# A change to a kernel

A Trainium2 kernel in raw Bass. Each change is traced through the code before it is run; then its result is given, and at the end why.

## The inputs

From the reference program:

~~~python
kernel_name = 'mk_xattn_seq_d1_seqx_r4_64a91f'
~~~

The reference program's inputs, by name, type and shape:

~~~text
x: float32 [16, 112, 320]
ctx_2048: float32 [16, 375, 512]
fside_S_0: float32 [112]
L0_xattn_W_q: float32 [320, 320]
L0_xattn_W_k: float32 [512, 320]
L0_xattn_W_v: float32 [512, 320]
L0_xattn_W_k_ip: float32 [512, 320]
L0_xattn_W_v_ip: float32 [512, 320]
L0_xattn_W_out: float32 [320, 320]
L0_xattn_b_out: float32 [320]
~~~

## The kernel

This version passes the check below. Parts that the changes do not touch are left out, as marked.

~~~python
import concourse.bass as bass
from concourse import mybir
from concourse.alu_op_type import AluOpType as ALU
from contextlib import ExitStack
F32 = mybir.dt.float32
F16 = mybir.dt.float16
ACT = mybir.ActivationFunctionType
AX = mybir.AxisListType
B, S, C = 16, 112, 320
T, E = 375, 512
NIP = 4
TX = T - NIP
H = 20
DH = C // H
P = 128
EC = E // P
CC = (C + P - 1) // P
CR = C - (CC - 1) * P
TC = P
NT = 3
TROWS = [min(TC, TX - i * TC) for i in range(NT)]
NG = C // 32
HH = H // 2
VW = DH + 1 + NIP
OW = HH * 2 * VW
EPS = 1e-12
SEM_SCALE = 0.5
W_UP = 64.0
G_DOWN = 1.0 / 64.0
Q_SCALE = DH ** -0.5
NM = 10
PIECE_Q, PIECES_K, PIECES_V, PIECES_G = 0, (1, 2, 3), (5, 7, 9), (4, 6, 8)
PIECE_TURN_G = PIECES_G[-1]
START_ORDER = (*PIECES_G, PIECE_Q, *PIECES_K, *PIECES_V)
TURNED_G = 160
G_DIAG = 384
NL = 4
MAKE_STEP = {0: (0, 0, 2), **{2 * k - 1 + half: (k, half, half + 1) for k in range(1, NM) for half in range(2)}}
TAKE_STEP = {2 * k + 1: k for k in range(NM)}
NX = EC + 1
PIECES_TEXT, PIECE_X = tuple(range(EC)), EC
SPLIT_STEP = {2: 0, 4: 1, 6: 2, 8: 3, 10: 4}
POOL_PIECES = (0, 1, 2, 3, PIECE_X)
DVE_PIECES = tuple(k for k in range(NX) if k not in POOL_PIECES)
NF = 4
FINISH_STEP = {12: 0, 14: 1, 16: 2, 18: 3}
LAST_FINISH_STEP = {13: 0, 15: 1, 17: 2, 19: 3}
HI_SLOTS = LO_SLOTS = 4
VAL_LATER = 2
AHEAD_VALS_STEP, AHEAD_NORM_STEPS, AHEAD_POW_STEPS = 13, (14, 15, 16, 17), (18, 19)
VALS_STEP, POW_STEPS, EXP_STEP = 2, (5, 6), 9
SOFT_AT = {(3, 1): 0, (3, 2): 1, (4, 0): 2, (4, 1): 3,
           (7, 2): 4, (8, 0): 5, (8, 1): 6, (8, 2): 7, (9, 0): 8, (9, 1): 9,
           (10, 1): 10, (10, 2): 11, (11, 0): 12}
SOFT_LATER = 1
SOFT = len(SOFT_AT)
SOFT_NORMS, SOFT_ARGS = 4, 10
TEXT_OUT_STEP = 8
K_IP_STEP, RESIDUAL_STEP = 1, 11
POWS = len(AHEAD_POW_STEPS) + len(POW_STEPS)
POW_HEADS = H // POWS
AHEAD = 1 + SOFT_NORMS
Q_STACK_STEP, K_STACK_STEP, LOAD_X_STEP = 2, 8, 17
VIP_AT = {(0, 1): 2, (0, 16): 3, (0, 17): 3, (0, 18): 3, (0, 19): 3, (1, 0): 1, (1, 1): 3, (1, 7): 1, (1, 9): 1}
S_PAD = P
T_PAD = NT * P
def place(a, k):
    return START_ORDER.index(k) if a.n == 0 else k
def channels(j):
    return P if j < CC - 1 else CR
class Batch:
    def __init__(self, n, odd, pair):
        self.n, self.odd, self.pair = n, odd, pair
    def next(self):
        return Batch(self.n + 1, 1 - self.odd, self.pair + self.odd)
    def last(self):
        return Batch(self.n - 1, 1 - self.odd, self.pair - (1 - self.odd))
def build(nc, x, x_t, ctx_t, ip, ip_t, mask, w_q, w_k, w_v, w_k_ip, w_v_ip, w_out, b_out, out):
    scratch = nc.dram_tensor("v_ip_scratch", (B * NIP, C), F32, kind="Internal").ap()
    stack = ExitStack()
    with stack:
        def sb(name, shape, dt=F32):
            return stack.enter_context(nc.sbuf_tensor(name, shape, dt))
        def ps(name, shape):
            return stack.enter_context(nc.psum_tensor(name, shape, F32))
        def sem(name):
            return stack.enter_context(nc.semaphore(name))
# ... lines 88 to 123 left out
        k_hi = sb("k_hi", [P, CC, T], F16)
        k_lo = sb("k_lo", [P, CC, T], F16)
        q_hi = sb("q_hi", [P, CC, 2, S_PAD], F16)
        q_lo = sb("q_lo", [P, CC, 2, S_PAD], F16)
        k_st = [sb(f"k_st{i}", [P, NG, T], F16) for i in range(2)]
        q_st = [sb(f"q_st{i}", [P, NG, 2, S_PAD], F16) for i in range(2)]
        gram_hi = [sb(f"gram_hi{i}", [TC, NT, TX], F16) for i in range(2)]
        gram_lo = [sb(f"gram_lo{i}", [TC, NT, TX], F16) for i in range(2)]
        gram_2hi = sb("gram_2hi", [TC, 2, TX], F16)
        val = [sb(f"val{i}", [TC, NT, H, 2 * VW], F16) for i in range(2)]
        low = sb("low", [S, 4])
        prob = sb("prob", [S, 4, T])
        prob_hi = sb("prob_hi", [S, HI_SLOTS, T_PAD], F16)
        prob_lo = sb("prob_lo", [S, LO_SLOTS, T_PAD], F16)
        pT_hi = sb("pT_hi", [TC, HI_SLOTS, NT, S_PAD], F16)
        pT_lo = sb("pT_lo", [TC, LO_SLOTS, NT, S_PAD], F16)
        dual = sb("dual", [S, 2, TX])
        quad_junk = sb("quad_junk", [S, 2, TX])
        quad = [sb(f"quad{i}", [S, H]) for i in range(2)]
# ... lines 143 to 160 left out
        ps_val = ps("ps_val", [P, 512])
# ... lines 162 to 168 left out
        s_vip_out, s_vip_in = sem("s_vip_out"), sem("s_vip_in")
        s_kst = [sem(f"s_kst{i}") for i in range(2)]
        s_qst = [sem(f"s_qst{i}") for i in range(2)]
        s_store = sem("s_store")
        s_zero, s_const, s_qmask, s_wsplit_hi, s_wsplit_lo = (sem(n) for n in ("s_zero", "s_const", "s_qmask", "s_wsplit_hi", "s_wsplit_lo"))
        s_wk_last = sem("s_wk_last")
        s_pool_set, s_fill, s_ipsq, s_ipdiag = sem("s_pool_set"), sem("s_fill"), sem("s_ipsq"), sem("s_ipdiag")
        s_setup_pe, s_setup_ev = sem("s_setup_pe"), sem("s_setup_ev")
        s_prep, s_prep_hi, s_prep_lo, s_part_lo = sem("s_prep"), sem("s_prep_hi"), sem("s_prep_lo"), sem("s_part_lo")
        s_split_hi, s_split_lo, s_split_pool = sem("s_split_hi"), sem("s_split_lo"), sem("s_split_pool")
        s_xbias, s_kip = sem("s_xbias"), sem("s_kip")
        s_score, s_low, s_prob = sem("s_score"), sem("s_low"), sem("s_prob")
        s_ip_score = sem("s_ip_score")
        s_prob_hi, s_prob_lo, s_dual = sem("s_prob_hi"), sem("s_prob_lo"), sem("s_dual")
        s_pT, s_pT_hi = sem("s_pT"), sem("s_pT_hi")
        s_pT_lo = [sem(f"s_pT_lo{i}") for i in range(LO_SLOTS)]
        s_gram, s_val, s_quad, s_half = sem("s_gram"), sem("s_val"), sem("s_quad"), sem("s_half")
        s_ahead = sem("s_ahead")
        s_vals, s_chain, s_soft, s_rn = sem("s_vals"), sem("s_chain"), sem("s_soft"), sem("s_rn")
        s_fin_exp, s_attn_hi = sem("s_fin_exp"), sem("s_attn_hi")
        s_text_out, s_fin, s_fin_ev = sem("s_text_out"), sem("s_fin"), sem("s_fin_ev")
        SETUP_BANKS = (ps_prep[0], ps_gram[0], ps_gram[1])
        block = stack.enter_context(nc.Block())
        def reached(eng, s, value):
            if not (isinstance(value, int) and value <= 0):
                eng.wait_ge(s, value)
        def all_batches(body, tail):
            for n in range(B):
                body(Batch(n, n % 2, n // 2), n < B - 1, n < B - 2, n > 0)
            tail(Batch(B, 0, B // 2))
        def load_rows(eng, dst, src, s):
            eng.dma_start(dst[:, 0:CC - 1, 0:C], src[0:(CC - 1) * P, :].rearrange("(c p) n -> p c n", p=P)).then_inc(s, 16)
            eng.dma_start(dst[0:CR, CC - 1, 0:C], src[(CC - 1) * P:C, :]).then_inc(s, 16)
        def load_context_weight(eng, i):
            eng.dma_start(w_raw[:, :, i, :], (w_k, w_v, w_k_ip, w_v_ip)[i].rearrange("(c p) n -> p c n", p=P)).then_inc(s_w[i], 16)
        def restack(dst, srcs, terms):
            return [(dst[32 * term:32 * term + 32, q::4], srcs[term][32 * q:32 * q + 32, 0:len(range(q, NG, 4))])
                    for q in range(4) for term in terms]
        def q_restack(odd, terms):
            return restack(q_st[odd], (q_hi, q_hi, q_lo, q_lo), terms)
        def k_restack(odd, terms):
            return restack(k_st[odd], (k_hi, k_lo, k_hi, k_lo), terms)
        @block.sync
        def _(sp):
            def load_ctx(a):
                sp.wait_ge(s_split_hi, NX * (a.n - 1) + PIECES_TEXT[-1] + 1)
                sp.wait_ge(s_split_lo, len(DVE_PIECES) * a.n)
                sp.wait_ge(s_split_pool, len(POOL_PIECES) * a.n - 1)
                sp.dma_start(ctx_sb[:, :, :], ctx_t[a.n, :, :].rearrange("(c p) t -> p c t", p=P)).then_inc(s_ctx, 16)
            def load_xt(a):
                reached(sp, s_split_hi, NX * (a.n - 1))
                reached(sp, s_split_pool, len(POOL_PIECES) * (a.n - 1))
                sp.dma_start(xt_sb[a.odd][:, 0:CC - 1, :], x_t[a.n, 0:(CC - 1) * P, :].rearrange("(c p) s -> p c s", p=P)).then_inc(s_xt[a.odd], 16)
                sp.dma_start(xt_sb[a.odd][0:CR, CC - 1, :], x_t[a.n, (CC - 1) * P:C, :]).then_inc(s_xt[a.odd], 16)
            def load_x(a):
                reached(sp, s_xbias, a.n - 1)
                sp.dma_start(x_sb[a.odd][:, :], x[a.n, :, :]).then_inc(s_x[a.odd], 16)
            def stack_q(a, terms=range(4), part=slice(0, 16)):
                if part.start == 0:
                    reached(sp, s_score, H * (a.n - 1))
                    sp.wait_ge(s_prep_lo, NM * a.n + place(a, PIECE_Q) + 1)
                for dst, src in q_restack(a.odd, terms)[part]:
                    sp.dma_start(dst, src).then_inc(s_qst[a.odd], 16)
            def stack_k(a, terms=range(4), part=slice(0, 16)):
                if part.start == 0:
                    sp.wait_ge(s_prep_lo, NM * a.n + place(a, PIECES_K[-1]) + 1)
                    sp.wait_ge(s_kip, a.n + 1)
                for dst, src in k_restack(a.odd, terms)[part]:
                    sp.dma_start(dst, src).then_inc(s_kst[a.odd], 16)
            def turn_lo(b, h):
                g = H * b.n + h
                sp.wait_ge(s_prob_lo, g + 1)
                reached(sp, s_val, g + 1 - LO_SLOTS)
                sp.dma_start_transpose(pT_lo[:, h % LO_SLOTS, :, 0:S], prob_lo[:, h % LO_SLOTS, :]).then_inc(s_pT_lo[h % LO_SLOTS], 16)
            def bring_v_ip():
                sp.wait_ge(s_setup_ev, 4)
                sp.dma_start(scratch[:, :], vip_rows[:, :]).then_inc(s_vip_out, 16)
            def spread_v_ip(h0, h1):
                if h0 == 0:
                    sp.wait_ge(s_vip_out, 16)
                    sp.wait_ge(s_pool_set, 1)
                vip_view = scratch.rearrange("(n b) c -> n b c", n=NIP)
                for h in range(h0, h1):
                    sp.dma_start(vip_diag[h * NIP:(h + 1) * NIP, :, h * DH:(h + 1) * DH],
                                 vip_view[:, :, h * DH:(h + 1) * DH]).then_inc(s_vip_in, 16)
# ... lines 254 to 264 left out
            sp.dma_start(bias_sb[:, :], b_out.partition_broadcast(S)).then_inc(s_small, 16)
            sp.dma_start(mask_sb[:, :], mask.rearrange("(s a) -> s a", a=1)).then_inc(s_small, 16)
            sp.wait_ge(s_const, 3)
            stack_q(Batch(0, 0, 0), (0, 1))
            stack_k(Batch(0, 0, 0), (1,))
            load_rows(sp, wo_sb, w_out, s_wo)
            load_x(Batch(0, 0, 0))
            for h in range(2):
                turn_lo(Batch(0, 0, 0), h)
            def body(b, prepare, turning, finishing):
                for h in range(H):
                    if h + 2 < H:
                        turn_lo(b, h + 2)
                    elif prepare:
                        turn_lo(b.next(), h + 2 - H)
                    if turning and h == 0:
                        load_ctx(b.next().next())
                        load_xt(b.next().next())
                    if (b.n, h) == (0, 0):
                        bring_v_ip()
                    if (b.n, h) in VIP_AT:
                        done = sum(VIP_AT[at] for at in VIP_AT if at < (b.n, h))
                        spread_v_ip(done, done + VIP_AT[b.n, h])
                    if prepare and 0 <= h - Q_STACK_STEP < 8:
                        stack_q(b.next(), part=slice(2 * (h - Q_STACK_STEP), 2 * (h - Q_STACK_STEP) + 2))
                    if prepare and 0 <= h - K_STACK_STEP < 8:
                        stack_k(b.next(), part=slice(2 * (h - K_STACK_STEP), 2 * (h - K_STACK_STEP) + 2))
                    if prepare and h == LOAD_X_STEP:
                        load_x(b.next())
            all_batches(body, lambda b: None)
        @block.gpsimd
        def _(pool):
# ... lines 297 to 307 left out
            nc.gpsimd.affine_select(out=head_rows[:, :, :], in_=head_rows[:, :, :], compare_op=ALU.is_ge, fill=0.0,
                                    base=0, pattern=[[-DH, 2], [-2 * DH, 4]], channel_multiplier=1).then_inc(s_fill, 1)
            pool.wait_ge(s_fill, 2)
            nc.gpsimd.affine_select(out=head_rows[:, :, :], in_=head_rows[:, :, :], compare_op=ALU.is_ge, fill=0.0,
                                    base=DH - 1, pattern=[[DH, 2], [2 * DH, 4]], channel_multiplier=-1).then_inc(s_const, 1)
# ... lines 313 to 315 left out
                nc.gpsimd.memset(t_[:, :, :, S:S_PAD], 0.0)
            for t_ in (kip_hi, kip_lo):
                nc.gpsimd.memset(t_[:, CC - 1, :, :], 0.0)
            nc.gpsimd.memset(ident_16[:, :], 0.0).then_inc(s_fill, 1)
            pool.wait_ge(s_fill, 3)
            nc.gpsimd.affine_select(out=ident_16[:, :], in_=ident_16[:, :], compare_op=ALU.not_equal, fill=1.0,
                                    base=0, pattern=[[-1, P]], channel_multiplier=1).then_inc(s_const, 1)
            nc.gpsimd.memset(minus_half[:, :], -0.5)
            nc.gpsimd.memset(ones[:, :], 1.0)
            nc.gpsimd.memset(attn[:, C:CC * P], 0.0)
            nc.gpsimd.memset(prob_hi[:, :, TX:T_PAD], 0.0)
            nc.gpsimd.memset(prob_lo[:, :, TX:T_PAD], 0.0)
            for v in val:
                nc.gpsimd.memset(v[:, :, :, DH:DH + 1], 1.0)
                nc.gpsimd.memset(v[:, :, :, VW + DH:VW + DH + 1], 0.0)
            nc.gpsimd.memset(vip_diag[:, :, :], 0.0).then_inc(s_pool_set, 1)
            def residual(a):
                pool.wait_ge(s_x[a.odd], 16 * (a.pair + 1))
                reached(pool, s_fin_ev, NF * (a.n - 1))
                nc.gpsimd.tensor_tensor(x_bias[a.odd][:, :], x_sb[a.odd][:, :], bias_sb[:, :], ALU.add).then_inc(s_xbias, 1)
            def batch_k_ip(a):
                reached(pool, s_kst[1 - a.odd], 256 * (a.last().pair + 1))
                for k_, ip in ((k_hi, kip_hi), (k_lo, kip_lo)):
                    last = nc.gpsimd.tensor_copy(k_[:, :, TX:T], ip[:, :, :, bass.ds(a.n, 1)].rearrange("p c n a -> p c (n a)"))
                last.then_inc(s_kip, 1)
            pool.wait_ge(s_setup_ev, 2)
            batch_k_ip(Batch(0, 0, 0))
            pool.wait_ge(s_ipsq, 1)
            pool.wait_ge(s_pool_set, 1)
            nc.gpsimd.tensor_tensor(ip_norm[:, 2:3], ip_norm[:, 1:2], minus_half[0:B * NIP, 0:1], ALU.pow).then_inc(s_pool_set, 1)
            pool.wait_ge(s_small, 32)
            def split_lo(a, k):
                pool.wait_ge(s_split_hi, NX * a.n + k + 1)
                if k in PIECES_TEXT:
                    hi, lo = (t[a.odd][:, k, 0:T] for t in (text_hi, text_lo))
                    last = nc.gpsimd.tensor_tensor(lo, ctx_sb[:, k, :], hi, ALU.subtract)
                else:
                    last = nc.gpsimd.tensor_tensor(x_lo[:, :, :], xt_sb[a.odd][:, :, :], x_hi[:, :, :], ALU.subtract)
                last.then_inc(s_split_pool, 1)
            def probs_lo(b, h):
                g = H * b.n + h
                pool.wait_ge(s_prob_hi, g + 1)
                reached(pool, s_pT_lo[h % LO_SLOTS], 16 * (g // LO_SLOTS))
                nc.gpsimd.tensor_tensor(prob_lo[:, h % LO_SLOTS, 0:TX], prob[:, h % 4, 0:TX], prob_hi[:, h % HI_SLOTS, 0:TX],
                                        ALU.subtract).then_inc(s_prob_lo, 1)
            def sum_values(f, half):
                pool.wait_ge(s_half, 2 * f.n + half + 1)
                o = half_sb[f.odd][:, half, :].rearrange("s (h w) -> s h w", w=2 * VW)
                return nc.gpsimd.tensor_tensor(vals[:, half * HH:(half + 1) * HH, :], o[:, :, 0:VW], o[:, :, VW:2 * VW], ALU.add)
            def inverse_roots(part):
                h0 = part * POW_HEADS
                nc.gpsimd.tensor_tensor(nrm[:, 3, h0:h0 + POW_HEADS], nrm[:, 2, h0:h0 + POW_HEADS],
                                        minus_half[0:S, 0:POW_HEADS], ALU.pow).then_inc(s_rn, 1)
# ... lines 369 to 389 left out
            def body(b, prepare, turning, finishing):
                for h in range(H):
                    if h + 2 < H:
                        probs_lo(b, h + 2)
                    elif prepare:
                        probs_lo(b.next(), h + 2 - H)
                    if finishing:
                        end(b.last(), h)
                    end_ahead(b, h)
                    if prepare and h == K_IP_STEP:
                        batch_k_ip(b.next())
                    if h == RESIDUAL_STEP:
                        residual(b)
                    if turning and SPLIT_STEP.get(h - 4) in POOL_PIECES:
                        split_lo(b.next().next(), SPLIT_STEP[h - 4])
            def tail(b):
                for step in range(TEXT_OUT_STEP + 1):
                    end(b.last(), step)
            all_batches(body, tail)
        @block.tensor
        def _(pe):
# ... lines 411 to 475 left out
            def scores(b, h):
                g = H * b.n + h
                if h == 0:
                    pe.wait_ge(s_kst[b.odd], 256 * (b.pair + 1))
                    pe.wait_ge(s_qst[b.odd], 256 * (b.pair + 1))
                reached(pe, s_prob, g - 1)
                reached(pe, s_ip_score, g - 1)
                nc.tensor.matmul(ps_score[h % 2][:, 0:T], q_st[b.odd][:, h // 2, h % 2, :], k_st[b.odd][:, h // 2, :],
                                 start=True, stop=True).then_inc(s_score, 1)
            def transposes(b, h):
                g = H * b.n + h
# ... lines 487 to 491 left out
                                               ident_16[0:S, 0:S])
                last.then_inc(s_pT, 1)
            def gram_part(b, h, i):
                hi, gh, gl = pT_hi[0:TROWS[i], h % HI_SLOTS, i, :], gram_hi[b.odd], gram_lo[b.odd]
                nc.tensor.matmul(ps_gram[h % 2][:, 0:TX], hi, gh[0:TROWS[i], i, :], start=(i == 0), stop=False, skip_group_check=True)
                last = nc.tensor.matmul(ps_gram[h % 2][:, i * TC:TX], hi, gl[0:TROWS[i], i, i * TC:TX], start=False,
                                        stop=(i == NT - 1), skip_group_check=True)
                if i == NT - 1:
                    last.then_inc(s_gram, 1)
            def val_part(b, h, i):
                r, o, v = TROWS[i], h % HH * 2 * VW, val[b.odd]
                nc.tensor.matmul(ps_val[:, o:o + 2 * VW], pT_hi[0:r, h % HI_SLOTS, i, :], v[0:r, i, h, :], start=(i == 0), stop=False,
                                 skip_group_check=True)
                last = nc.tensor.matmul(ps_val[:, o:o + VW], pT_lo[0:r, h % LO_SLOTS, i, :], v[0:r, i, h, 0:VW], start=False,
                                        stop=(i == NT - 1), skip_group_check=True)
                if i == NT - 1:
                    last.then_inc(s_val, 1)
            def values_ready(b, h):
                g = H * b.n + h
                pe.wait_ge(s_pT_lo[h % LO_SLOTS], 16 * (g // LO_SLOTS + 1))
                if h % HH == 0:
                    reached(pe, s_half, 2 * b.n + h // HH)
            def products(b, h):
                g = H * b.n + h
                if h == 0:
                    pe.wait_ge(s_prep_lo, NM * (b.n + 1))
                pe.wait_ge(s_pT_hi, g + 1)
                reached(pe, s_quad, g - 1)
                late = (b, h - VAL_LATER) if h >= VAL_LATER else (b.last(), h - VAL_LATER + H)
                if g < VAL_LATER:
                    for i in range(NT):
                        gram_part(b, h, i)
                elif late[1] % HH == 0:
                    for i in range(NT):
                        gram_part(b, h, i)
                    values_ready(*late)
                    for i in range(NT):
                        val_part(*late, i)
                else:
                    gram_part(b, h, 0)
                    values_ready(*late)
                    for i in range(NT):
                        val_part(*late, i)
                        if i + 1 < NT:
                            gram_part(b, h, i + 1)
            def late_values(b, h):
                values_ready(b, h)
                for i in range(NT):
                    val_part(b, h, i)
# ... lines 541 to 593 left out
            def body(b, prepare, turning, finishing):
                finish_step = FINISH_STEP if prepare else LAST_FINISH_STEP
                for h in range(H):
                    if h + 3 < H:
                        scores(b, h + 3)
                    elif prepare:
                        scores(b.next(), h + 3 - H)
                    if h + 1 < H:
                        transposes(b, h + 1)
                    elif prepare:
                        transposes(b.next(), 0)
                    if finishing and h in finish_step:
                        finish(b.last(), finish_step[h], NM * (b.n + 1) + (h // 2 if prepare else 0))
                    products(b, h)
                    if prepare and h in MAKE_STEP:
                        k, half0, half1 = MAKE_STEP[h]
                        make(b.next(), k, half0=half0, half1=half1, at=h)
            def tail(b):
                for h in range(H - VAL_LATER, H):
                    late_values(b.last(), h)
                for k in range(NF):
                    finish(b.last(), k, NM * B)
            all_batches(body, tail)
        @block.scalar
        def _(act):
# ... lines 619 to 632 left out
            def make_hi(a, k, banks=ps_prep):
                bank = banks[place(a, k) % len(banks)]
                act.wait_ge(s_prep, NM * a.n + place(a, k) + 1)
                if k in PIECES_K:
                    j = k - PIECES_K[0]
                    if j == 0:
                        reached(act, s_kst[1 - a.odd], 256 * (a.last().pair + 1))
                    m = channels(j)
                    last = nc.scalar.activation(k_hi[0:m, j, 0:TX], bank[0:m, 0:TX], ACT.Copy, scale=1.0 / W_UP)
                elif k == PIECE_Q:
                    reached(act, s_qst[1 - a.odd], 256 * (a.last().pair + 1))
                    for e in range(2):
                        last = nc.scalar.activation(q_hi[:, :, e, 0:S], bank[:, 0:CC * S].rearrange("p (c s) -> p c s", s=S),
                                                    ACT.Copy, scale=q_mask[:, e:e + 1])
# ... lines 647 to 664 left out
            def exps(b, h):
# ... lines 666 to 671 left out
                if h == 0:
                    reached(act, s_soft, SOFT * (b.n - 2) + SOFT_ARGS)
                nc.scalar.activation(ip_score[b.odd][:, h, :], ps_score[h % 2][0:S, TX:T], ACT.Copy).then_inc(s_ip_score, 1)
            def turned_out(b, h):
                g = H * b.n + h
                act.wait_ge(s_pT, g + 1)
                reached(act, s_val, g + 1 - HI_SLOTS)
                turned = ps_pT[:, :].bitcast(F16)[:, 0:NT * S]
                nc.scalar.activation(pT_hi[:, h % HI_SLOTS, :, 0:S], turned.rearrange("p (c s) -> p c s", s=S), ACT.Copy).then_inc(s_pT_hi, 1)
            def probs_hi(b, h):
                g = H * b.n + h
                act.wait_ge(s_prob, g + 1)
                reached(act, s_pT, g + 1 - HI_SLOTS)
                reached(act, s_prob_lo, g + 1 - HI_SLOTS)
                reached(act, s_dual, g + 1 - HI_SLOTS)
                nc.scalar.activation(prob_hi[:, h % HI_SLOTS, 0:TX], prob[:, h % 4, 0:TX], ACT.Copy).then_inc(s_prob_hi, 1)
            def half_out(b, half):
                act.wait_ge(s_val, H * b.n + (half + 1) * HH)
                if half == 0:
                    reached(act, s_text_out, b.n - 1)
                    reached(act, s_soft, SOFT * (b.n - 2) + SOFT_ARGS)
                nc.scalar.activation(half_sb[b.odd][:, half, :], ps_val[0:S, 0:OW], ACT.Copy).then_inc(s_half, 1)
            def fin_exp(f):
                act.wait_ge(s_soft, SOFT * f.n + SOFT_ARGS)
                reached(act, s_soft, SOFT * f.n)
                nc.scalar.activation(fexp[:, :, :], fused[:, :, :], ACT.Exp).then_inc(s_fin_exp, 1)
            def attn_out(f):
                act.wait_ge(s_fin, NF * f.n + 3)
                nc.scalar.activation(attn_hi[:, :, :].rearrange("p c s -> p (c s)"), ps_prep[1][:, 0:CC * S], ACT.Copy).then_inc(s_attn_hi, 1)
            def store(f):
                act.wait_ge(s_fin_ev, NF * (f.n + 1))
                act.dma_start(out[f.n, :, :], out_sb[:, :]).then_inc(s_store, 16)
# ... lines 704 to 707 left out
            def split_weight(hi, raw, s, loads):
                act.wait_ge(s, 16 * loads)
                nc.scalar.activation(hi, raw, ACT.Copy, scale=W_UP).then_inc(s_wsplit_hi, 1)
# ... lines 711 to 738 left out
            def body(b, prepare, turning, finishing):
                for h in range(H):
                    if h + 1 < H:
                        turned_out(b, h + 1)
                    elif prepare:
                        turned_out(b.next(), 0)
                    if prepare and h in TAKE_STEP:
                        make_hi(b.next(), TAKE_STEP[h])
                    if turning and h in SPLIT_STEP:
                        split_hi(b.next().next(), SPLIT_STEP[h])
                    if finishing and (FINISH_STEP if prepare else LAST_FINISH_STEP).get(h) == 2:
                        attn_out(b.last())
                    if h + 3 < H:
                        exps(b, h + 3)
                    elif prepare:
                        exps(b.next(), h + 3 - H)
                    if h + 2 < H:
                        probs_hi(b, h + 2)
                    elif prepare:
                        probs_hi(b.next(), h + 2 - H)
                    if h == HH - 1 + VAL_LATER:
                        half_out(b, 0)
                    if finishing and h == VAL_LATER - 1:
                        half_out(b.last(), 1)
                    if finishing and h == EXP_STEP + (0 if prepare else SOFT_LATER):
                        fin_exp(b.last())
                    if finishing and h == H - 1:
                        store(b.last())
            def tail(b):
                half_out(b.last(), 1)
                fin_exp(b.last())
                attn_out(b.last())
                store(b.last())
                act.wait_ge(s_store, 16 * B)
            all_batches(body, tail)
        @block.vector
        def _(dve):
            def low_part(out_, psum, scale, hi):
                return nc.vector.scalar_tensor_tensor(out=out_, in0=psum, scalar=scale, in1=hi, op0=ALU.mult, op1=ALU.subtract)
            def add_part(io, psum, scale):
                return nc.vector.scalar_tensor_tensor(out=io, in0=psum, scalar=scale, in1=io, op0=ALU.mult, op1=ALU.add)
            def split_lo(a, k):
                dve.wait_ge(s_split_hi, NX * a.n + k + 1)
                if k in PIECES_TEXT:
                    hi, lo = (t[a.odd][:, k, 0:T] for t in (text_hi, text_lo))
                    last = nc.vector.tensor_tensor(lo, ctx_sb[:, k, :], hi, ALU.subtract)
                else:
                    last = nc.vector.tensor_tensor(x_lo[:, :, :], xt_sb[a.odd][:, :, :], x_hi[:, :, :], ALU.subtract)
                last.then_inc(s_split_pool if k in POOL_PIECES else s_split_lo, 1)
            def make_lo(a, k, banks=ps_prep):
                bank = banks[place(a, k) % len(banks)]
                dve.wait_ge(s_prep_hi, NM * a.n + place(a, k) + 1)
                if k in PIECES_K:
                    j = k - PIECES_K[0]
                    m = channels(j)
                    if j == 0:
                        reached(dve, s_kst[1 - a.odd], 256 * (a.last().pair + 1))
                    last = low_part(k_lo[0:m, j, 0:TX], bank[0:m, 0:TX], 1.0 / W_UP, k_hi[0:m, j, 0:TX])
                    if k == PIECES_K[-1]:
                        last.then_inc(s_part_lo, 1)
                        dve.wait_ge(s_part_lo, NL * (a.n + 1) if a.n == 0 else NL * a.n + 1)
                        last = add_part(k_lo[0:m, j, 0:TX], bank[m:2 * m, 0:TX], 1.0 / W_UP)
                elif k == PIECE_Q:
                    reached(dve, s_qst[1 - a.odd], 256 * (a.last().pair + 1))
                    for e in range(2):
                        last = low_part(q_lo[:, :, e, 0:S], bank[:, 0:CC * S].rearrange("p (c s) -> p c s", s=S),
                                        q_mask[:, e:e + 1], q_hi[:, :, e, 0:S])
# ... lines 806 to 827 left out
            def minimum(b, h):
                g = H * b.n + h
                dve.wait_ge(s_score, g + 1)
                reached(dve, s_prob, g - 3)
                nc.vector.tensor_reduce(low[:, h % 4:h % 4 + 1], ps_score[h % 2][0:S, 0:TX], AX.X, ALU.min).then_inc(s_low, 1)
            def duals(b, h):
                g = H * b.n + h
                dve.wait_ge(s_prob_hi, g + 1)
                reached(dve, s_quad, g - 1)
                nc.vector.scalar_tensor_tensor(out=dual[:, h % 2, :], in0=prob[:, h % 4, 0:TX], scalar=2.0, in1=prob_hi[:, h % HI_SLOTS, 0:TX],
                                               op0=ALU.mult, op1=ALU.subtract).then_inc(s_dual, 1)
# ... lines 839 to 854 left out
            def norms_ahead(f, k):
                dve.wait_ge(s_ahead, AHEAD * f.n + k + 1)
                if k == 0:
                    dve.wait_ge(s_quad, H * f.n + HH)
                    dve.wait_ge(s_text_out, f.n)
                norms(f, k, 0, HH).then_inc(s_ahead, 1)
            def soft(f, k):
                def over_ip(v):
                    return v.unsqueeze(2).to_broadcast([S, H, NIP])
                v, reduce, pair = nc.vector, nc.vector.tensor_reduce, nc.vector.tensor_tensor
                if k:
                    reached(dve, s_soft, SOFT * f.n + k)
                if k < SOFT_NORMS:
                    if k == 0:
                        dve.wait_ge(s_vals, f.n + 1)
                        dve.wait_ge(s_quad, H * (f.n + 1))
                        reached(dve, s_text_out, f.n)
                    last = norms(f, k, HH, H)
                elif k == 4:
                    dve.wait_ge(s_rn, POWS * (f.n + 1))
                    reached(dve, s_fin_exp, f.n)
                    last = pair(nrm[:, 0, :], nrm[:, 3, :], rsum[:, :], ALU.mult)
                elif k == 5:
                    last = pair(fused[:, :, :], vals[:, :, DH + 1:VW], over_ip(nrm[:, 0, :]), ALU.mult)
                elif k == 6:
                    inv = ip_inv[:, :, bass.ds(f.n, 1)].rearrange("s n b -> s b n").to_broadcast([S, H, NIP])
                    last = pair(fused[:, :, :], fused[:, :, :], inv, ALU.mult)
                elif k == 7:
                    dve.wait_ge(s_ip_score, H * (f.n + 1))
                    last = pair(fused[:, :, :], fused[:, :, :], ip_score[f.odd][:, :, :], ALU.subtract)
                elif k == 8:
                    last = reduce(fmax[:, 0, :], fused[:, :, :], AX.X, ALU.max)
                elif k == 9:
                    last = pair(fused[:, :, :], fused[:, :, :], over_ip(fmax[:, 0, :]), ALU.subtract)
                elif k == 10:
                    dve.wait_ge(s_fin_exp, f.n + 1)
                    last = reduce(fmax[:, 1, :], fexp[:, :, :], AX.X, ALU.add)
                elif k == 11:
                    last = v.reciprocal(fmax[:, 2, :], fmax[:, 1, :])
                else:
                    reached(dve, s_fin, NF * f.n)
                    last = v.scalar_tensor_tensor(out=fprob[:, :, :], in0=fexp[:, :, :], scalar=mask_sb[:, 0:1], in1=over_ip(fmax[:, 2, :]),
                                                  op0=ALU.mult, op1=ALU.mult)
                last.then_inc(s_soft, 1)
# ... lines 899 to 922 left out
            def split_weight(n, lo, raw, hi):
                dve.wait_ge(s_wsplit_hi, n + 1)
                low_part(lo, raw, W_UP, hi).then_inc(s_wsplit_lo, 1)
            def copy_q(pieces):
                for dst, src in pieces:
                    nc.vector.tensor_copy(dst, src).then_inc(s_qst[0], 16)
# ... lines 929 to 981 left out
            def body(b, prepare, turning, finishing):
                later = 0 if prepare else SOFT_LATER
                finish_step = FINISH_STEP if prepare else LAST_FINISH_STEP
                def softly(h, place):
                    if finishing and (h - later, place) in SOFT_AT:
                        soft(b.last(), SOFT_AT[h - later, place])
                for h in range(H):
                    if h + 3 < H:
                        minimum(b, h + 3)
                    elif prepare:
                        minimum(b.next(), h + 3 - H)
                    softly(h, 0)
                    if h + 1 < H:
                        duals(b, h + 1)
                    elif prepare:
                        duals(b.next(), 0)
                    if prepare and h in TAKE_STEP:
                        make_lo(b.next(), TAKE_STEP[h])
                    if finishing and h in finish_step:
                        finish(b.last(), finish_step[h])
                    softly(h, 1)
                    quadratic(b, h)
                    softly(h, 2)
                    if turning and SPLIT_STEP.get(h) in DVE_PIECES:
                        split_lo(b.next().next(), SPLIT_STEP[h])
                    if h in AHEAD_NORM_STEPS:
                        norms_ahead(b, AHEAD_NORM_STEPS.index(h))
            def tail(b):
                for k in range(SOFT):
                    soft(b.last(), k)
                for k in range(NF):
                    finish(b.last(), k)
            all_batches(body, tail)
_INS = ['fside_S_0', 'L0_xattn_W_q', 'L0_xattn_W_k', 'L0_xattn_W_v', 'L0_xattn_W_k_ip', 'L0_xattn_W_v_ip',
        'L0_xattn_W_out', 'L0_xattn_b_out']
def kernel(**inputs):
# ... lines 1018 to 1026 left out
    for name, value in laid.items():
        a = np.ascontiguousarray(value)
        arrays[f"in_{name}"] = a
        args.append(nc.dram_tensor(f"in_{name}", a.shape, mybir.dt.from_np(a.dtype), kind="ExternalInput").ap())
    args.append(nc.dram_tensor("out_0", (B, S, C), F32, kind="ExternalOutput").ap())
# ... lines 1032 to 1035 left out
~~~

## The check

Each version is built for the chip and then run in the instruction-level simulator with its race detector on. The run must end, and the outputs must be finite and agree with the reference within bounds. A version can fail by a data race, a semaphore race, a deadlock, NaN or inf, wrong values, a read of memory that it has not written, or a refusal by the build. The simulator fills memory that was never written with NaN and refuses most reads of bytes that still belong to an earlier tile. The race detector takes semaphore waits and drains, with what follows from them, as order. Queue order serves between TensorE's matmuls and transposes, except in the row-tile case below; on another engine it does not order a compute instruction's write after an earlier compute instruction's read, whatever the distance. It also counts as data races, when nothing orders them, two engines on one PSUM bank and 32-partition quadrant, reads included; two matmuls from different row tiles of one tiling mode into one bank and quadrant; and two Pool instructions in which different Q7 cores both read or both write the same 16 partitions, the cores being counted from each operand's start partition. A wait on an engine's compute instruction covers its earlier compute instructions. Most reads of SBUF or PSUM bytes last written under another tensor's name are refused, padding included.

## Change 1, to the kernel above

~~~diff
--- before.py
+++ after.py
@@ -45,11 +45,12 @@
 NF = 4
 FINISH_STEP = {12: 0, 14: 1, 16: 2, 18: 3}
 LAST_FINISH_STEP = {13: 0, 15: 1, 17: 2, 19: 3}
-HI_SLOTS = LO_SLOTS = 4
-VAL_LATER = 2
-AHEAD_VALS_STEP, AHEAD_NORM_STEPS, AHEAD_POW_STEPS = 13, (14, 15, 16, 17), (18, 19)
-VALS_STEP, POW_STEPS, EXP_STEP = 2, (5, 6), 9
-SOFT_AT = {(3, 1): 0, (3, 2): 1, (4, 0): 2, (4, 1): 3,
+HI_SLOTS = 4
+PT_HI_SLOTS, LO_PAIRS, PT_LO_PAIRS = 8, 2, 4
+VAL_LATER = 3
+AHEAD_VALS_STEP, AHEAD_NORM_STEPS, AHEAD_POW_STEPS = 14, (15, 15, 16, 16), (18, 19)
+VALS_STEP, POW_STEPS, EXP_STEP = 3, (5, 6), 9
+SOFT_AT = {(4, 0): 0, (4, 1): 1, (4, 2): 2, (5, 0): 3,
            (7, 2): 4, (8, 0): 5, (8, 1): 6, (8, 2): 7, (9, 0): 8, (9, 1): 9,
            (10, 1): 10, (10, 2): 11, (11, 0): 12}
 SOFT_LATER = 1
@@ -76,6 +77,8 @@
     def last(self):
         return Batch(self.n - 1, 1 - self.odd, self.pair - (1 - self.odd))
 def build(nc, x, x_t, ctx_t, ip, ip_t, mask, w_q, w_k, w_v, w_k_ip, w_v_ip, w_out, b_out, out):
+    k_bounce = nc.dram_tensor("k_bounce", (2, 2, CC * P, T), F16, kind="Internal").ap()
+    q_bounce = nc.dram_tensor("q_bounce", (2, 2, CC * P, 2 * S_PAD), F16, kind="Internal").ap()
     scratch = nc.dram_tensor("v_ip_scratch", (B * NIP, C), F32, kind="Internal").ap()
     stack = ExitStack()
     with stack:
@@ -134,9 +137,9 @@
         low = sb("low", [S, 4])
         prob = sb("prob", [S, 4, T])
         prob_hi = sb("prob_hi", [S, HI_SLOTS, T_PAD], F16)
-        prob_lo = sb("prob_lo", [S, LO_SLOTS, T_PAD], F16)
-        pT_hi = sb("pT_hi", [TC, HI_SLOTS, NT, S_PAD], F16)
-        pT_lo = sb("pT_lo", [TC, LO_SLOTS, NT, S_PAD], F16)
+        prob_lo = sb("prob_lo", [S, LO_PAIRS, 2, T_PAD], F16)
+        pT_hi = sb("pT_hi", [TC, PT_HI_SLOTS, NT, S_PAD], F16)
+        pT_lo = sb("pT_lo", [TC, PT_LO_PAIRS, 2 * NT, S_PAD], F16)
         dual = sb("dual", [S, 2, TX])
         quad_junk = sb("quad_junk", [S, 2, TX])
         quad = [sb(f"quad{i}", [S, H]) for i in range(2)]
@@ -169,6 +172,7 @@
         s_vip_out, s_vip_in = sem("s_vip_out"), sem("s_vip_in")
         s_kst = [sem(f"s_kst{i}") for i in range(2)]
         s_qst = [sem(f"s_qst{i}") for i in range(2)]
+        s_k_out, s_q_out = sem("s_k_out"), sem("s_q_out")
         s_store = sem("s_store")
         s_zero, s_const, s_qmask, s_wsplit_hi, s_wsplit_lo = (sem(n) for n in ("s_zero", "s_const", "s_qmask", "s_wsplit_hi", "s_wsplit_lo"))
         s_wk_last = sem("s_wk_last")
@@ -181,7 +185,7 @@
         s_ip_score = sem("s_ip_score")
         s_prob_hi, s_prob_lo, s_dual = sem("s_prob_hi"), sem("s_prob_lo"), sem("s_dual")
         s_pT, s_pT_hi = sem("s_pT"), sem("s_pT_hi")
-        s_pT_lo = [sem(f"s_pT_lo{i}") for i in range(LO_SLOTS)]
+        s_pT_lo = [sem(f"s_pT_lo{i}") for i in range(PT_LO_PAIRS)]
         s_gram, s_val, s_quad, s_half = sem("s_gram"), sem("s_val"), sem("s_quad"), sem("s_half")
         s_ahead = sem("s_ahead")
         s_vals, s_chain, s_soft, s_rn = sem("s_vals"), sem("s_chain"), sem("s_soft"), sem("s_rn")
@@ -196,6 +200,8 @@
             for n in range(B):
                 body(Batch(n, n % 2, n // 2), n < B - 1, n < B - 2, n > 0)
             tail(Batch(B, 0, B // 2))
+        def stacked(a):
+            return 256 + 64 * a.pair if a.odd == 0 else 64 * (a.pair + 1)
         def load_rows(eng, dst, src, s):
             eng.dma_start(dst[:, 0:CC - 1, 0:C], src[0:(CC - 1) * P, :].rearrange("(c p) n -> p c n", p=P)).then_inc(s, 16)
             eng.dma_start(dst[0:CR, CC - 1, 0:C], src[(CC - 1) * P:C, :]).then_inc(s, 16)
@@ -223,23 +229,47 @@
             def load_x(a):
                 reached(sp, s_xbias, a.n - 1)
                 sp.dma_start(x_sb[a.odd][:, :], x[a.n, :, :]).then_inc(s_x[a.odd], 16)
-            def stack_q(a, terms=range(4), part=slice(0, 16)):
-                if part.start == 0:
-                    reached(sp, s_score, H * (a.n - 1))
-                    sp.wait_ge(s_prep_lo, NM * a.n + place(a, PIECE_Q) + 1)
-                for dst, src in q_restack(a.odd, terms)[part]:
-                    sp.dma_start(dst, src).then_inc(s_qst[a.odd], 16)
-            def stack_k(a, terms=range(4), part=slice(0, 16)):
-                if part.start == 0:
-                    sp.wait_ge(s_prep_lo, NM * a.n + place(a, PIECES_K[-1]) + 1)
-                    sp.wait_ge(s_kip, a.n + 1)
-                for dst, src in k_restack(a.odd, terms)[part]:
-                    sp.dma_start(dst, src).then_inc(s_kst[a.odd], 16)
+            def stack_first_q(terms):
+                sp.wait_ge(s_prep_lo, START_ORDER.index(PIECE_Q) + 1)
+                for dst, src in q_restack(0, terms):
+                    sp.dma_start(dst, src).then_inc(s_qst[0], 16)
+            def stack_first_k(terms):
+                sp.wait_ge(s_prep_lo, START_ORDER.index(PIECES_K[-1]) + 1)
+                sp.wait_ge(s_kip, 1)
+                for dst, src in k_restack(0, terms):
+                    sp.dma_start(dst, src).then_inc(s_kst[0], 16)
+            def q_to_dram(a):
+                sp.wait_ge(s_prep_lo, NM * a.n + place(a, PIECE_Q) + 1)
+                if a.n >= 2:
+                    sp.wait_ge(s_qst[a.odd], stacked(a) - 64)
+                for hl, part in enumerate((q_hi, q_lo)):
+                    sp.dma_start(q_bounce[a.odd, hl].rearrange("(c p) s -> p c s", p=P),
+                                 part[:, :, :, :].rearrange("p c e s -> p c (e s)")).then_inc(s_q_out, 16)
+            def k_to_dram(a):
+                sp.wait_ge(s_prep_lo, NM * a.n + place(a, PIECES_K[-1]) + 1)
+                sp.wait_ge(s_kip, a.n + 1)
+                if a.n >= 2:
+                    sp.wait_ge(s_kst[a.odd], stacked(a) - 64)
+                for hl, part in enumerate((k_hi, k_lo)):
+                    sp.dma_start(k_bounce[a.odd, hl].rearrange("(c p) t -> p c t", p=P), part[:, :, :]).then_inc(s_k_out, 16)
+            def stack_q(a, terms):
+                sp.wait_ge(s_q_out, 32 * a.n)
+                reached(sp, s_score, H * (a.n - 1))
+                for term in terms:
+                    sp.dma_start(q_st[a.odd][32 * term:32 * term + 32, :, :, :].rearrange("p g e s -> p g (e s)"),
+                                 q_bounce[a.odd, (0, 0, 1, 1)[term], 0:C].rearrange("(g p) s -> p g s", p=32)).then_inc(s_qst[a.odd], 16)
+            def stack_k(a, terms):
+                sp.wait_ge(s_k_out, 32 * a.n)
+                reached(sp, s_score, H * (a.n - 1))
+                for term in terms:
+                    sp.dma_start(k_st[a.odd][32 * term:32 * term + 32, :, :],
+                                 k_bounce[a.odd, (0, 1, 0, 1)[term], 0:C].rearrange("(g p) t -> p g t", p=32)).then_inc(s_kst[a.odd], 16)
             def turn_lo(b, h):
-                g = H * b.n + h
-                sp.wait_ge(s_prob_lo, g + 1)
-                reached(sp, s_val, g + 1 - LO_SLOTS)
-                sp.dma_start_transpose(pT_lo[:, h % LO_SLOTS, :, 0:S], prob_lo[:, h % LO_SLOTS, :]).then_inc(s_pT_lo[h % LO_SLOTS], 16)
+                pair = (H * b.n + h) // 2
+                sp.wait_ge(s_prob_lo, 2 * pair + 2)
+                reached(sp, s_val, 2 * (pair + 1 - PT_LO_PAIRS))
+                sp.dma_start_transpose(pT_lo[:, pair % PT_LO_PAIRS, :, 0:S],
+                                       prob_lo[:, pair % LO_PAIRS, :, :].rearrange("s a t -> s (a t)")).then_inc(s_pT_lo[pair % PT_LO_PAIRS], 16)
             def bring_v_ip():
                 sp.wait_ge(s_setup_ev, 4)
                 sp.dma_start(scratch[:, :], vip_rows[:, :]).then_inc(s_vip_out, 16)
@@ -265,18 +295,17 @@
             sp.dma_start(bias_sb[:, :], b_out.partition_broadcast(S)).then_inc(s_small, 16)
             sp.dma_start(mask_sb[:, :], mask.rearrange("(s a) -> s a", a=1)).then_inc(s_small, 16)
             sp.wait_ge(s_const, 3)
-            stack_q(Batch(0, 0, 0), (0, 1))
-            stack_k(Batch(0, 0, 0), (1,))
+            stack_first_q((0, 1))
+            stack_first_k((1,))
             load_rows(sp, wo_sb, w_out, s_wo)
             load_x(Batch(0, 0, 0))
-            for h in range(2):
-                turn_lo(Batch(0, 0, 0), h)
+            turn_lo(Batch(0, 0, 0), 0)
             def body(b, prepare, turning, finishing):
                 for h in range(H):
-                    if h + 2 < H:
-                        turn_lo(b, h + 2)
-                    elif prepare:
-                        turn_lo(b.next(), h + 2 - H)
+                    if h % 2 and h + 1 < H:
+                        turn_lo(b, h + 1)
+                    elif h % 2 and prepare:
+                        turn_lo(b.next(), 0)
                     if turning and h == 0:
                         load_ctx(b.next().next())
                         load_xt(b.next().next())
@@ -285,10 +314,14 @@
                     if (b.n, h) in VIP_AT:
                         done = sum(VIP_AT[at] for at in VIP_AT if at < (b.n, h))
                         spread_v_ip(done, done + VIP_AT[b.n, h])
-                    if prepare and 0 <= h - Q_STACK_STEP < 8:
-                        stack_q(b.next(), part=slice(2 * (h - Q_STACK_STEP), 2 * (h - Q_STACK_STEP) + 2))
-                    if prepare and 0 <= h - K_STACK_STEP < 8:
-                        stack_k(b.next(), part=slice(2 * (h - K_STACK_STEP), 2 * (h - K_STACK_STEP) + 2))
+                    if prepare and h == Q_STACK_STEP:
+                        q_to_dram(b.next())
+                    if prepare and 0 <= h - Q_STACK_STEP - 3 < 2:
+                        stack_q(b.next(), range(2 * (h - Q_STACK_STEP - 3), 2 * (h - Q_STACK_STEP - 3) + 2))
+                    if prepare and h == K_STACK_STEP:
+                        k_to_dram(b.next())
+                    if prepare and 0 <= h - K_STACK_STEP - 3 < 2:
+                        stack_k(b.next(), range(2 * (h - K_STACK_STEP - 3), 2 * (h - K_STACK_STEP - 3) + 2))
                     if prepare and h == LOAD_X_STEP:
                         load_x(b.next())
             all_batches(body, lambda b: None)
@@ -316,6 +349,8 @@
                 nc.gpsimd.memset(t_[:, :, :, S:S_PAD], 0.0)
             for t_ in (kip_hi, kip_lo):
                 nc.gpsimd.memset(t_[:, CC - 1, :, :], 0.0)
+            for k_ in (k_hi, k_lo):
+                nc.gpsimd.memset(k_[:, CC - 1, :], 0.0)
             nc.gpsimd.memset(ident_16[:, :], 0.0).then_inc(s_fill, 1)
             pool.wait_ge(s_fill, 3)
             nc.gpsimd.affine_select(out=ident_16[:, :], in_=ident_16[:, :], compare_op=ALU.not_equal, fill=1.0,
@@ -324,7 +359,7 @@
             nc.gpsimd.memset(ones[:, :], 1.0)
             nc.gpsimd.memset(attn[:, C:CC * P], 0.0)
             nc.gpsimd.memset(prob_hi[:, :, TX:T_PAD], 0.0)
-            nc.gpsimd.memset(prob_lo[:, :, TX:T_PAD], 0.0)
+            nc.gpsimd.memset(prob_lo[:, :, :, TX:T_PAD], 0.0)
             for v in val:
                 nc.gpsimd.memset(v[:, :, :, DH:DH + 1], 1.0)
                 nc.gpsimd.memset(v[:, :, :, VW + DH:VW + DH + 1], 0.0)
@@ -334,7 +369,7 @@
                 reached(pool, s_fin_ev, NF * (a.n - 1))
                 nc.gpsimd.tensor_tensor(x_bias[a.odd][:, :], x_sb[a.odd][:, :], bias_sb[:, :], ALU.add).then_inc(s_xbias, 1)
             def batch_k_ip(a):
-                reached(pool, s_kst[1 - a.odd], 256 * (a.last().pair + 1))
+                reached(pool, s_kst[1 - a.odd], stacked(a.last()) if a.n else 0)
                 for k_, ip in ((k_hi, kip_hi), (k_lo, kip_lo)):
                     last = nc.gpsimd.tensor_copy(k_[:, :, TX:T], ip[:, :, :, bass.ds(a.n, 1)].rearrange("p c n a -> p c (n a)"))
                 last.then_inc(s_kip, 1)
@@ -355,8 +390,9 @@
             def probs_lo(b, h):
                 g = H * b.n + h
                 pool.wait_ge(s_prob_hi, g + 1)
-                reached(pool, s_pT_lo[h % LO_SLOTS], 16 * (g // LO_SLOTS))
-                nc.gpsimd.tensor_tensor(prob_lo[:, h % LO_SLOTS, 0:TX], prob[:, h % 4, 0:TX], prob_hi[:, h % HI_SLOTS, 0:TX],
+                freed = g // 2 - LO_PAIRS
+                reached(pool, s_pT_lo[freed % PT_LO_PAIRS], 16 * (freed // PT_LO_PAIRS + 1))
+                nc.gpsimd.tensor_tensor(prob_lo[:, g // 2 % LO_PAIRS, g % 2, 0:TX], prob[:, h % 4, 0:TX], prob_hi[:, h % HI_SLOTS, 0:TX],
                                         ALU.subtract).then_inc(s_prob_lo, 1)
             def sum_values(f, half):
                 pool.wait_ge(s_half, 2 * f.n + half + 1)
@@ -476,8 +512,8 @@
             def scores(b, h):
                 g = H * b.n + h
                 if h == 0:
-                    pe.wait_ge(s_kst[b.odd], 256 * (b.pair + 1))
-                    pe.wait_ge(s_qst[b.odd], 256 * (b.pair + 1))
+                    pe.wait_ge(s_kst[b.odd], stacked(b))
+                    pe.wait_ge(s_qst[b.odd], stacked(b))
                 reached(pe, s_prob, g - 1)
                 reached(pe, s_ip_score, g - 1)
                 nc.tensor.matmul(ps_score[h % 2][:, 0:T], q_st[b.odd][:, h // 2, h % 2, :], k_st[b.odd][:, h // 2, :],
@@ -492,23 +528,23 @@
                                                ident_16[0:S, 0:S])
                 last.then_inc(s_pT, 1)
             def gram_part(b, h, i):
-                hi, gh, gl = pT_hi[0:TROWS[i], h % HI_SLOTS, i, :], gram_hi[b.odd], gram_lo[b.odd]
+                hi, gh, gl = pT_hi[0:TROWS[i], (H * b.n + h) % PT_HI_SLOTS, i, :], gram_hi[b.odd], gram_lo[b.odd]
                 nc.tensor.matmul(ps_gram[h % 2][:, 0:TX], hi, gh[0:TROWS[i], i, :], start=(i == 0), stop=False, skip_group_check=True)
                 last = nc.tensor.matmul(ps_gram[h % 2][:, i * TC:TX], hi, gl[0:TROWS[i], i, i * TC:TX], start=False,
                                         stop=(i == NT - 1), skip_group_check=True)
                 if i == NT - 1:
                     last.then_inc(s_gram, 1)
             def val_part(b, h, i):
-                r, o, v = TROWS[i], h % HH * 2 * VW, val[b.odd]
-                nc.tensor.matmul(ps_val[:, o:o + 2 * VW], pT_hi[0:r, h % HI_SLOTS, i, :], v[0:r, i, h, :], start=(i == 0), stop=False,
+                g, r, o, v = H * b.n + h, TROWS[i], h % HH * 2 * VW, val[b.odd]
+                nc.tensor.matmul(ps_val[:, o:o + 2 * VW], pT_hi[0:r, g % PT_HI_SLOTS, i, :], v[0:r, i, h, :], start=(i == 0), stop=False,
                                  skip_group_check=True)
-                last = nc.tensor.matmul(ps_val[:, o:o + VW], pT_lo[0:r, h % LO_SLOTS, i, :], v[0:r, i, h, 0:VW], start=False,
+                last = nc.tensor.matmul(ps_val[:, o:o + VW], pT_lo[0:r, g // 2 % PT_LO_PAIRS, g % 2 * NT + i, :], v[0:r, i, h, 0:VW], start=False,
                                         stop=(i == NT - 1), skip_group_check=True)
                 if i == NT - 1:
                     last.then_inc(s_val, 1)
             def values_ready(b, h):
-                g = H * b.n + h
-                pe.wait_ge(s_pT_lo[h % LO_SLOTS], 16 * (g // LO_SLOTS + 1))
+                pair = (H * b.n + h) // 2
+                pe.wait_ge(s_pT_lo[pair % PT_LO_PAIRS], 16 * (pair // PT_LO_PAIRS + 1))
                 if h % HH == 0:
                     reached(pe, s_half, 2 * b.n + h // HH)
             def products(b, h):
@@ -636,11 +672,11 @@
                 if k in PIECES_K:
                     j = k - PIECES_K[0]
                     if j == 0:
-                        reached(act, s_kst[1 - a.odd], 256 * (a.last().pair + 1))
+                        reached(act, s_kst[1 - a.odd], stacked(a.last()) if a.n else 0)
                     m = channels(j)
                     last = nc.scalar.activation(k_hi[0:m, j, 0:TX], bank[0:m, 0:TX], ACT.Copy, scale=1.0 / W_UP)
                 elif k == PIECE_Q:
-                    reached(act, s_qst[1 - a.odd], 256 * (a.last().pair + 1))
+                    reached(act, s_qst[1 - a.odd], stacked(a.last()) if a.n else 0)
                     for e in range(2):
                         last = nc.scalar.activation(q_hi[:, :, e, 0:S], bank[:, 0:CC * S].rearrange("p (c s) -> p c s", s=S),
                                                     ACT.Copy, scale=q_mask[:, e:e + 1])
@@ -675,9 +711,9 @@
             def turned_out(b, h):
                 g = H * b.n + h
                 act.wait_ge(s_pT, g + 1)
-                reached(act, s_val, g + 1 - HI_SLOTS)
+                reached(act, s_val, g + 1 - PT_HI_SLOTS)
                 turned = ps_pT[:, :].bitcast(F16)[:, 0:NT * S]
-                nc.scalar.activation(pT_hi[:, h % HI_SLOTS, :, 0:S], turned.rearrange("p (c s) -> p c s", s=S), ACT.Copy).then_inc(s_pT_hi, 1)
+                nc.scalar.activation(pT_hi[:, g % PT_HI_SLOTS, :, 0:S], turned.rearrange("p (c s) -> p c s", s=S), ACT.Copy).then_inc(s_pT_hi, 1)
             def probs_hi(b, h):
                 g = H * b.n + h
                 act.wait_ge(s_prob, g + 1)
@@ -792,14 +828,14 @@
                     j = k - PIECES_K[0]
                     m = channels(j)
                     if j == 0:
-                        reached(dve, s_kst[1 - a.odd], 256 * (a.last().pair + 1))
+                        reached(dve, s_kst[1 - a.odd], stacked(a.last()) if a.n else 0)
                     last = low_part(k_lo[0:m, j, 0:TX], bank[0:m, 0:TX], 1.0 / W_UP, k_hi[0:m, j, 0:TX])
                     if k == PIECES_K[-1]:
                         last.then_inc(s_part_lo, 1)
                         dve.wait_ge(s_part_lo, NL * (a.n + 1) if a.n == 0 else NL * a.n + 1)
                         last = add_part(k_lo[0:m, j, 0:TX], bank[m:2 * m, 0:TX], 1.0 / W_UP)
                 elif k == PIECE_Q:
-                    reached(dve, s_qst[1 - a.odd], 256 * (a.last().pair + 1))
+                    reached(dve, s_qst[1 - a.odd], stacked(a.last()) if a.n else 0)
                     for e in range(2):
                         last = low_part(q_lo[:, :, e, 0:S], bank[:, 0:CC * S].rearrange("p (c s) -> p c s", s=S),
                                         q_mask[:, e:e + 1], q_hi[:, :, e, 0:S])
@@ -1004,8 +1040,9 @@
                     softly(h, 2)
                     if turning and SPLIT_STEP.get(h) in DVE_PIECES:
                         split_lo(b.next().next(), SPLIT_STEP[h])
-                    if h in AHEAD_NORM_STEPS:
-                        norms_ahead(b, AHEAD_NORM_STEPS.index(h))
+                    for k in range(SOFT_NORMS):
+                        if h == AHEAD_NORM_STEPS[k]:
+                            norms_ahead(b, k)
             def tail(b):
                 for k in range(SOFT):
                     soft(b.last(), k)
~~~

### Trace

1. Hunks in order.
 - Constants: `HI_SLOTS = 4`, `PT_HI_SLOTS, LO_PAIRS, PT_LO_PAIRS = 8, 2, 4`, `VAL_LATER = 3`, changed ahead and value steps, and the first four `SOFT_AT` entries moved.
 - DRAM `k_bounce`, `q_bounce`; tiles `prob_lo`, `pT_hi`, `pT_lo` reshaped; `s_k_out`, `s_q_out` added; four `s_pT_lo`.
 - `stacked(a)` gives the counts for `s_kst`, `s_qst`.
 - SP: batch 0 restacks directly; later batches go SBUF to DRAM to SBUF. `turn_lo` turns a pair of heads.
 - Pool: new memsets of `k_hi`, `k_lo` chunk `CC - 1`; `probs_lo` reindexed.
 - PE and ACT: global slot indices for `pT_hi` and `pT_lo`. ACT and DVE: `stacked` waits. DVE: `norms_ahead` may run twice in a step.

2. Stacking counts. In batch 0, q and k still fill 16 pieces of 16, some from `copy_q`: 256. Each later batch adds four DMAs of 16: 64. `stacked` gives a=0: 256, a=1: 64, a=2: 320, a=3: 128, a=15: 64*8 = 512. These are full totals per parity, so `pe.wait_ge(s_kst[b.odd], stacked(b))` means all four DMAs landed. The Trainium skill, DMA page, says that only the full increment means landed data and that one queue does not order DMAs; here each total is complete before the next batch of that parity starts.

3. Is the new layout the same? The old one put group q::4 of quadrant q, so group g held `src[32*(g%4)+p, g//4]`, channel 32g+p. The bounce writes row c*128+p, and `rearrange("(g p) s -> p g s", p=32)` over 0:C reads row 32g+p: equal. Terms (0,0,1,1) for q and (0,1,0,1) for k match `(q_hi, q_hi, q_lo, q_lo)` and `(k_hi, k_lo, k_hi, k_lo)`.

4. Bounce hazards. RAW: `sp.wait_ge(s_q_out, 32 * a.n)`, with a=1 giving 32 (two DMAs) and a=15 giving 480. WAR on DRAM: for a=2 the wait is 320-64 = 256, for a=3 it is 64, so the earlier stack out of that parity is done. WAR on `q_hi`: ACT waits `stacked(a.last())`, and those stack DMAs were issued after `s_q_out` was full, so the DRAM copy has finished reading. The k path mirrors this, and Pool's `batch_k_ip` has the same wait. WAR on `q_st` and `k_st`: `reached(sp, s_score, H * (a.n - 1))` covers scores of a-2.

5. Does the bounce read unwritten bytes? `q_hi[:, :, e, 0:S]` is written on all 128 partitions; columns S:S_PAD were already read by the old restack. For k, chunk 2 rows 64 to 127 were not read before. The new `memset(k_[:, CC - 1, :], 0.0)` supplies columns 0:TX there, and the `tensor_copy` into `k_[:, :, TX:T]` supplies the rest from zeroed `kip` rows. SP waits `s_const` 3, whose last visible increment follows these memsets on Pool.

6. Can that memset race with ACT's first write of `k_hi[0:64, 2, 0:TX]` or DVE's first write of `k_lo[0:64, 2, 0:TX]`? The memset precedes `ident_16`'s `s_fill` increment, then `s_const`. In batch 0 piece 3 has place 6, after `PIECES_G`, whose last is `PIECE_TURN_G` at place 2. If that turn uses `ident_16`, `s_prep` carries the order to ACT, and `s_prep_hi` to DVE. `make` and the setup are left out, so this chain is probable but not printed. The neighbouring `kip` memset in chunk 2 has no increment of its own either, so its evacuation needs the same kind of order. Pool's own later copy follows `pool.wait_ge(s_fill, 3)`, an explicit wait covering the memset. No printed line shows a fault.

7. Pair turning. Pool writes g into pair slot g//2%2, half g%2. Four calls:
 - g=0: freed=-2, value 16*(-1+1)=0, skipped.
 - g=2: freed=-1, also 0.
 - g=4: freed=0, slot 0, 16.
 - g=39: pair 19, freed=17, slot 1, 16*5=80: turns 1, 5, 9, 13, 17 of slot 1 are five increments.
 So no slot is overwritten before its transpose. `turn_lo` pair 4 waits `s_val` 2, pair 159 waits 312: values of pair-4 are complete, which also leaves only one turn open per semaphore.

8. Shapes of the turn: source [112, 768], output [128, 6, 112]. 112 is a multiple of 16, dtype F16, and both starts are 32-byte aligned (slot strides 1536 bytes). Block a*3+i is head half a, piece i, matching `g % 2 * NT + i`. The padding columns TX:T_PAD are zeroed by the reshaped memset. All transposes remain on SP, one stream.

9. `pT_hi`: both matmuls and `turned_out` use g%8, needed since 20%8=4. ACT writes after `s_val` g-7, so values of g-8 are done; PE issues that head's gram before its values and completes in order. The padding memset for 4-D tiles still selects `S:S_PAD`; its tuple is left out.

10. Does SP stall others in a cycle? Step 1 turns heads 2 and 3: Pool makes 3 at its step 1. Step 19 turns next heads 0 and 1: Pool's step 19 makes 1. Step 2 `q_to_dram` needs DVE's step 1; stack q at 5 and 6. Step 8 `k_to_dram` needs DVE step 7 and Pool step 1. At that point turns through pair 4 (heads 8, 9) are issued, while Pool at step 8 writes head 10 and needs pair 3 only. Stack k at 11 and 12 precedes PE's scores of the next batch at step 17. The cycle suspicion falls.

11. `VAL_LATER = 3`. PE step 2 finishes value head 19 of the last batch; ACT step 2 runs `half_out(b.last(), 1)`; PE step 3 starts head 0 and waits `s_half` 2n. Step 12 finishes head 9, ACT evacuates at `HH - 1 + 3 = 12`, PE step 13 waits 2n+1. `late_values` in the tail covers 17, 18, 19. The `ps_val` bank is therefore not read and written together.

12. Moved softmax steps. Half 0 is out at ACT 12, Pool sums at 14, DVE norms at 15, 15, 16, 16, each waiting `s_ahead` 5n+k+1; powers follow at 18, 19. Half 1: ACT 2, Pool 3, soft 0 to 2 at DVE step 4, soft 3 at (5, 0), power at 5, 6. In the last batch `SOFT_LATER` moves soft 3 to (6, 0), while Pool may wait at 5. Pool has by then issued `probs_lo` 7; DVE at (6, 0) needs score 9, which needs probabilities through 7 and PE's step 5, with value head 2. None needs Pool past 5. Bodies of `end` and `end_ahead` are left out.

13. Space: `pT_hi` and `pT_lo` each grow 3072 bytes per partition, `prob_lo` stays equal; the total cannot be formed from the printed lines. Engines are legal: DMAs avoid PSUM and Pool touches SBUF.

14. Weighing: every printed slot, count and layout closes. The riskiest new access is the `k_hi`, `k_lo` memset before the first evacuation; its SP read is closed by `sp.wait_ge(s_const, 3)` and its ACT and DVE writes lean on unprinted setup waits. The forecast is a pass, with a small remainder for that race or for space.

Verdict before the run: it passes the check (chance of passing: 79 in 100).

### Result

The version passed the check. It also gave the right result on a Trainium2 chip.

## Why change 1 passed

A near version failed with a data race:

~~~text
RaceCondition: Serialization hazard (Pool instruction with Q7 core 4 writing SBUF partitions 64-79 then Pool instruction with Q7 core 0 writing SBUF partitions 64-79): the earlier instruction is Pool instruction #25 and engine Pool is only synchronized with Pool instructions through #14 when the current instruction issues; two Q7 cores both reading, or both writing, the same 16 SBUF partitions at the same time can corrupt data and hang the Pool engine (seen on trn2 hardware). Make the Pool engine wait for the earlier instruction's completion before it issues the current one.
Earlier instruction:
I-1126 :  PL Memset out=[dt.float16@kip_lo_set+128:[[192, 128], [1, 64]]] mode=Const constant=0 
[cut]
~~~

From that version to this one:

~~~diff
--- before.py
+++ after.py
@@ -351,5 +351,5 @@
                 nc.gpsimd.memset(t_[:, CC - 1, :, :], 0.0)
             for k_ in (k_hi, k_lo):
-                nc.gpsimd.memset(k_[CR:P, CC - 1, :], 0.0)
+                nc.gpsimd.memset(k_[:, CC - 1, :], 0.0)
             nc.gpsimd.memset(ident_16[:, :], 0.0).then_inc(s_fill, 1)
             pool.wait_ge(s_fill, 3)
~~~

The place where it could most easily have broken is the new clearing of the last chunk of `k_hi` and `k_lo`, needed because `k_to_dram` now copies all 128 partitions of chunk `CC - 1`, while only its first 64 (`CR = 320 - 256`) get keys.

The near version cleared just those rows, `k_[CR:P, CC - 1, :]`. That operand starts at partition 64, and the message counts Q7 cores from the operand's start: its core 0 writes partitions 64-79. The Pool memset of the `kip` chunk just before starts at partition 0, so there core 4 writes 64-79. The message names that earlier instruction, a `Memset` on `kip_lo_set`, and says Pool is only synchronized through #14 when the later one issues, the earlier being #25. The later instruction is cut from the message; it is likely the first `k_` memset. The rule is stated in the check and in the message, which reports the hazard as seen on trn2 hardware; it concerns partitions, so different tensors do not help.

`nc.gpsimd.memset(k_[:, CC - 1, :], 0.0)` starts at partition 0 like its neighbour. Each core then keeps its own 16 partitions in both, and no wait is needed. The price is that rows 0 to 63 are zeroed too, so the clear must precede ACT's and DVE's key writes; the passing run found no race there.

The trace in hindsight. The forecast was right, but the deciding risk was not examined. Steps 5 and 6 treated the new memset only as a question of unwritten bytes and of order against SP, ACT, DVE and Pool's own later copy; no step compared its start partition with the neighbouring Pool memsets, where the near version failed.

Recounted: `stacked` 256, 64, 320, 128, 512; freed 17 in slot 1 giving 80; the last `turn_lo` waiting 312.

Step 6 leaned on left-out setup lines ("probable but not printed"), step 12 on `end` and `end_ahead`, and step 13 could form no space total. The pass settles these for the simulator, and the chip run gave the right result.

To carry over. When a Pool instruction is added beside others with no wait between, compare the start partitions of their operands: a slice starting at partition 64 gives 64-79 to core 0, which a full-height neighbour gives to core 4.
